# A change to a kernel

A Trainium2 kernel in Tile. Each change is traced through the code before it is run; then its result is given, and at the end why.

## The inputs

From the reference program:

~~~python
kernel_name = 'mk_prb_d1_jaxref_r4_a6d52a'
~~~

The reference program's inputs, by name, type and shape:

~~~text
L0_attn_x: float32 [1, 4096, 256]
L0_attn_Wq: float32 [256, 256]
L0_attn_bq: float32 [256]
L0_attn_Wk: float32 [256, 256]
L0_attn_bk: float32 [256]
L0_attn_Wv: float32 [256, 256]
L0_attn_bv: float32 [256]
L0_attn_Wo: float32 [256, 256]
L0_attn_bo: float32 [256]
L0_attn_gamma: float32 [256]
L0_attn_beta: float32 [256]
L0_attn_W1: float32 [256, 1024]
L0_attn_b1: float32 [1024]
L0_attn_W2: float32 [1024, 256]
L0_attn_b2: float32 [256]
L0_ffn_gate_w: float32 [8, 256]
L0_ffn_gate_b: float32 [8]
L0_ffn_up_w: float32 [8, 816, 256]
L0_ffn_up_b: float32 [8, 816]
L0_ffn_gp_w: float32 [8, 816, 256]
L0_ffn_gp_b: float32 [8, 816]
L0_ffn_down_w: float32 [8, 256, 816]
L0_ffn_down_b: float32 [8, 256]
~~~

## The kernel

This version passes the check below.

~~~python
from contextlib import ExitStack
import concourse.bass as bass
import concourse.tile as tile
from concourse import mybir
from concourse.masks import make_identity
from concourse._compat import with_exitstack
F32 = mybir.dt.float32
AF = mybir.ActivationFunctionType
ALU = mybir.AluOpType
AX = mybir.AxisListType
PSUM = bass.MemoryType.PSUM
P = 128
S = 4096
D = 256
DC = D // P
H = 8
DH = D // H
WIN = 64
F1 = 1024
FC1 = F1 // P
E = 8
FE = 816
FCE = -(-FE // P)
NT = S // P
G = 512
NG = S // G
TG = G // P
EPS = 1e-5
MASKED = -1e30
LOWEST = -3e38
@with_exitstack
def block_kernel(ctx: ExitStack, tc: tile.TileContext, a: dict, out: bass.AP):
    nc = tc.nc
    const = ctx.enter_context(tc.tile_pool(name="const", bufs=1))
    small = ctx.enter_context(tc.tile_pool(name="small", bufs=2))
    accp = ctx.enter_context(tc.tile_pool(name="accp", bufs=1))
    wexp = ctx.enter_context(tc.tile_pool(name="wexp", bufs=2))
    acc = [accp.tile([P, TG, D], F32, tag=f"acc{g}", name=f"acc{g}") for g in range(NG)]
    for g in range(NG):
        nc.sync.dma_start(
            out=acc[g],
            in_=a["x"][g * G : (g + 1) * G, :].rearrange("(t p) d -> p t d", p=P),
        )
    xnT = accp.tile([P, DC, S + 2 * WIN], F32, tag="xnT", name="xnT")
    nc.gpsimd.memset(xnT[:, :, 0:WIN], 0.0)
    nc.gpsimd.memset(xnT[:, :, S + WIN :], 0.0)
    ident = const.tile([P, P], F32, tag="ident", name="ident")
    make_identity(nc, ident)
    def column(name, n):
        t = const.tile([P, n], F32, tag=name, name=name)
        nc.scalar.dma_start(out=t, in_=a[name])
        return t
    def row(name, n=D):
        t = const.tile([P, n], F32, tag=name, name=name)
        nc.scalar.dma_start(out=t, in_=a[name].partition_broadcast(P))
        return t
    def matrix(pool, name, n, chunks):
        t = pool.tile([P, chunks, n], F32, tag=name, name=name)
        nc.scalar.dma_start(out=t, in_=a[name].rearrange("(c p) n -> p c n", p=P))
        return t
    gate_w = matrix(const, "gate_w", E, DC)
    gate_b = row("gate_b", E)
    bq, bk = column("bq", DC), column("bk", DC)
    bv, bo = row("bv"), row("bo")
    gamma, beta = row("gamma"), row("beta")
    b1 = column("b1", FC1)
    up_b, gp_b = column("up_b", E * FCE), column("gp_b", E * FCE)
    tail_b = const.tile([E + 1, D], F32, tag="tail_b", name="tail_b")
    nc.scalar.dma_start(out=tail_b[0:E, :], in_=a["down_b"])
    nc.scalar.dma_start(out=tail_b[E : E + 1, :], in_=a["b2"])
    comb = const.tile([P, NT, E + 1], F32, tag="comb", name="comb")
    nc.vector.memset(comb, 1.0)
    def bcast(ap, n, at):
        shape = list(ap.shape)
        shape.insert(at, n)
        return ap.unsqueeze(at).to_broadcast(shape)
    def rstd_of(mv, n, name):
        ve = small.tile([P, n], F32, tag=f"ve{n}", name=f"ve_{name}")
        nc.vector.tensor_scalar(ve, mv[:, :, 1], EPS, None, ALU.add)
        y = small.tile([P, n], F32, tag=f"y{n}", name=f"y_{name}")
        nc.scalar.activation(y, ve, AF.Sqrt)
        nc.vector.reciprocal(y, y)
        t = small.tile([P, n], F32, tag=f"t{n}", name=f"t_{name}")
        nc.vector.tensor_tensor(t, y, y, ALU.mult)
        nc.vector.tensor_tensor(t, t, ve, ALU.mult)
        nc.vector.tensor_scalar(t, t, -0.5, 1.5, ALU.mult, ALU.add)
        r = small.tile([P, n], F32, tag=f"r{n}", name=f"r_{name}")
        nc.vector.tensor_tensor(r, y, t, ALU.mult)
        return r
    def moments(mv, x, name):
        st = small.tile([P, 6], F32, tag="st", name=f"st_{name}")
        nc.vector.bn_stats(st, x)
        nc.vector.bn_aggr(mv, st)
    def load_expert(e):
        gw = wexp.tile([P, DC, FE], F32, tag="gw", name=f"gw{e}")
        uw = wexp.tile([P, DC, FE], F32, tag="uw", name=f"uw{e}")
        dw = wexp.tile([P, FCE, D], F32, tag="dw", name=f"dw{e}")
        nc.sync.dma_start(out=gw, in_=a["gp_w"][e].rearrange("(c p) f -> p c f", p=P))
        nc.sync.dma_start(out=uw, in_=a["up_w"][e].rearrange("(c p) f -> p c f", p=P))
        whole = FE // P
        nc.sync.dma_start(
            out=dw[:, 0:whole, :],
            in_=a["down_w"][e, 0 : whole * P, :].rearrange("(c p) d -> p c d", p=P),
        )
        nc.sync.dma_start(out=dw[0 : FE - whole * P, whole, :], in_=a["down_w"][e, whole * P :, :])
        return gw, uw, dw
    with tc.tile_pool(name="xnp", bufs=1) as xnp:
        xn = [xnp.tile([P, TG, D], F32, tag=f"xn{g}", name=f"xn{g}") for g in range(NG)]
        mv2 = xnp.tile([P, NT, 2], F32, tag="mv2", name="mv2")
        with ExitStack() as att:
            wqkv = att.enter_context(tc.tile_pool(name="wqkv", bufs=1))
            kv = att.enter_context(tc.tile_pool(name="kv", bufs=2))
            Wq, Wk = matrix(wqkv, "Wq", D, DC), matrix(wqkv, "Wk", D, DC)
            Wv, Wo = matrix(wqkv, "Wv", D, DC), matrix(wqkv, "Wo", D, DC)
            mask = wqkv.tile([P, 4, 2 * P], F32, tag="mask", name="mask")
            nc.gpsimd.memset(mask, 0.0)
            for kind in range(4):
                def keep(base, step, channel, m=mask[:, kind, :]):
                    nc.gpsimd.affine_select(
                        out=m,
                        in_=m,
                        compare_op=ALU.is_ge,
                        fill=MASKED,
                        base=base,
                        pattern=[[step, 2 * P]],
                        channel_multiplier=channel,
                    )
                keep(0, 1, -1)
                keep(2 * WIN, -1, 1)
                if kind == 0:
                    keep(-WIN, 1, 0)
                if kind == 3:
                    keep(2 * P - WIN - 1, -1, 0)
            with (
                tc.tile_pool(name="ps1", bufs=4, space=PSUM) as ps1,
                tc.tile_pool(name="route", bufs=1) as route,
            ):
                for g in range(NG):
                    mv = small.tile([P, TG, 2], F32, tag="mv", name=f"mv{g}")
                    for t in range(TG):
                        moments(mv[:, t, :], acc[g][:, t, :], f"a{g}_{t}")
                    r = rstd_of(mv, TG, f"a{g}")
                    for t in range(TG):
                        nc.vector.tensor_scalar(
                            xn[g][:, t, :],
                            acc[g][:, t, :],
                            mv[:, t, 0:1],
                            r[:, t : t + 1],
                            ALU.subtract,
                            ALU.mult,
                        )
                    for c in range(DC):
                        pt = ps1.tile([P, G], F32, tag="pt", name=f"ptx{g}_{c}")
                        for t in range(TG):
                            nc.tensor.transpose(
                                pt[:, t * P : (t + 1) * P],
                                xn[g][:, t, c * P : (c + 1) * P],
                                ident,
                            )
                        to = xnT[:, c, WIN + g * G : WIN + (g + 1) * G]
                        if c % 2:
                            nc.scalar.copy(to, pt)
                        else:
                            nc.vector.tensor_copy(to, pt)
                    nc.gpsimd.tensor_tensor(xn[g], xn[g], bcast(bo, TG, 1), ALU.add)
                pl = ps1.tile([P, NT, E], F32, tag="pl", name="pl", bufs=1)
                for t in range(NT):
                    for c in range(DC):
                        nc.tensor.matmul(
                            pl[:, t, :],
                            xnT[:, c, WIN + t * P : WIN + (t + 1) * P],
                            gate_w[:, c, :],
                            start=(c == 0),
                            stop=(c == DC - 1),
                        )
                idx = route.tile([P, NT, E], F32, tag="idx", name="idx")
                for e in range(E):
                    nc.gpsimd.memset(idx[:, :, e : e + 1], float(e - E))
                def cube(name):
                    return route.tile([P, NT, E], F32, tag=name, name=name)
                def col(name):
                    return route.tile([P, NT], F32, tag=name, name=name)
                def wide(t):
                    return bcast(t, E, 2)
                lg = cube("lg")
                nc.vector.tensor_tensor(lg, pl, bcast(gate_b, NT, 1), ALU.add)
                m1 = col("m1")
                nc.vector.tensor_reduce(m1, lg, AX.X, ALU.max)
                sc = cube("sc")
                nc.vector.tensor_tensor(sc, lg, wide(m1), ALU.subtract)
                nc.scalar.activation(sc, sc, AF.Exp)
                z = col("z")
                nc.vector.tensor_reduce(z, sc, AX.X, ALU.add)
                nc.vector.reciprocal(z, z)
                nc.vector.tensor_tensor(sc, sc, wide(z), ALU.mult)
                def largest(name, values, most):
                    hot = cube(name)
                    nc.vector.tensor_tensor(hot, values, wide(most), ALU.is_equal)
                    nc.vector.tensor_tensor(hot, hot, idx, ALU.mult)
                    first = col(f"{name}i")
                    nc.vector.tensor_reduce(first, hot, AX.X, ALU.min)
                    nc.vector.tensor_tensor(hot, hot, wide(first), ALU.is_equal)
                    return hot
                hot1 = largest("hot1", lg, m1)
                rest = cube("rest")
                nc.vector.tensor_scalar(rest, hot1, LOWEST, None, ALU.mult)
                nc.vector.tensor_tensor(rest, rest, lg, ALU.add)
                m2 = col("m2")
                nc.vector.tensor_reduce(m2, rest, AX.X, ALU.max)
                hot2 = largest("hot2", rest, m2)
                nc.vector.tensor_tensor(hot1, hot1, hot2, ALU.add)
                nc.vector.tensor_tensor(sc, sc, hot1, ALU.mult)
                tot = col("tot")
                nc.vector.tensor_reduce(tot, sc, AX.X, ALU.add)
                nc.vector.tensor_scalar(tot, tot, 1e-20, None, ALU.add)
                nc.vector.reciprocal(tot, tot)
                nc.vector.tensor_tensor(comb[:, :, 0:E], sc, wide(tot), ALU.mult)
            pss = att.enter_context(tc.tile_pool(name="pss", bufs=2, space=PSUM))
            psm = att.enter_context(tc.tile_pool(name="psm", bufs=2, space=PSUM))
            pso = att.enter_context(tc.tile_pool(name="pso", bufs=2, space=PSUM))
            sp = att.enter_context(tc.tile_pool(name="sp", bufs=3))
            def bank(name):
                return psm.tile([P, G], F32, tag="bank", name=name)
            def project(w, lo, n, name):
                for c in range(DC):
                    pb = bank(f"{name}_{c}")
                    for k in range(DC):
                        nc.tensor.matmul(
                            pb[:, 0:n],
                            w[:, k, c * P : (c + 1) * P],
                            xnT[:, k, lo : lo + n],
                            start=(k == 0),
                            stop=(k == DC - 1),
                        )
                    yield c, pb
            def keys(j):
                lo = j * G
                n = min(G, S + 2 * WIN - lo)
                kt = kv.tile([P, DC, G], F32, tag="kt", name=f"kt{j}", bufs=3)
                for c, pb in project(Wk, lo, n, f"k{j}"):
                    nc.scalar.activation(
                        kt[:, c, 0:n], pb[:, 0:n], AF.Identity, bias=bk[:, c : c + 1]
                    )
                return kt
            def queries(g):
                qt = kv.tile([P, DC, G], F32, tag="qt", name=f"qt{g}")
                for c, pb in project(Wq, WIN + g * G, G, f"q{g}"):
                    nc.vector.tensor_scalar(
                        qt[:, c, :], pb, bq[:, c : c + 1], float(DH) ** -0.5, ALU.add, ALU.mult
                    )
                return qt
            def values(b):
                vt = kv.tile([P, H, DH + 1], F32, tag="vt", name=f"vt{b}", bufs=8)
                pb = bank(f"v{b}")
                for k in range(DC):
                    nc.tensor.matmul(
                        pb[:, 0:D],
                        xnT[:, k, b * P : (b + 1) * P],
                        Wv[:, k, :],
                        start=(k == 0),
                        stop=(k == DC - 1),
                    )
                nc.gpsimd.memset(vt[:, :, DH : DH + 1], 1.0)
                nc.vector.tensor_tensor(
                    vt[:, :, 0:DH],
                    pb[:, 0:D].rearrange("p (h d) -> p h d", h=H),
                    bv.rearrange("p (h d) -> p h d", h=H),
                    ALU.add,
                )
                return vt
            kts, vts = {0: keys(0)}, {0: values(0)}
            def scores(i, hp, qt):
                ps = pss.tile([P, 2, 2, 2 * P], F32, tag="ps", name=f"ps{i}_{hp}")
                for j in range(2):
                    b = i + j
                    spans = [(b, 2)] if b % TG < TG - 1 else [(b, 1), (b + 1, 1)]
                    for first, n in spans:
                        for hh in range(2):
                            h = 2 * hp + hh
                            c, r0 = h // 4, (h % 4) * DH
                            at = (first - b) * P
                            k0 = (first % TG) * P
                            q0 = (b % TG) * P
                            nc.tensor.matmul(
                                ps[:, hh, j, at : at + n * P],
                                qt[r0 : r0 + DH, c, q0 : q0 + P],
                                kts[first // TG][r0 : r0 + DH, c, k0 : k0 + n * P],
                                start=True,
                                stop=True,
                            )
                kind = 0 if i == 0 else 2 if i == NT - 2 else 1
                pr = sp.tile([P, 4, 2 * P], F32, tag="pr", name=f"pr{i}_{hp}")
                for hh in range(2):
                    nc.vector.tensor_tensor(
                        pr[:, 2 * hh : 2 * hh + 2, :], ps[:, hh, :, :], mask[:, kind : kind + 2, :], ALU.add
                    )
                nm = sp.tile([P, 4], F32, tag="nm", name=f"nm{i}_{hp}")
                nc.vector.tensor_reduce(nm, pr, AX.X, ALU.max, negate=True)
                for n in range(4):
                    nc.scalar.activation(
                        pr[:, n, :], pr[:, n, :], AF.Exp, bias=nm[:, n : n + 1]
                    )
                return pr
            def weigh(i, hp, pr, os):
                for hh in range(2):
                    h = 2 * hp + hh
                    pb = bank(f"pT{i}_{h}")
                    for n in range(4):
                        j, k = n // 2, n % 2
                        nc.tensor.transpose(
                            pb[:, n * P : (n + 1) * P],
                            pr[:, 2 * hh + j, k * P : (k + 1) * P],
                            ident,
                        )
                    prT = sp.tile([P, G], F32, tag="prT", name=f"prT{i}_{h}")
                    if hh:
                        nc.scalar.copy(prT, pb)
                    else:
                        nc.vector.tensor_copy(prT, pb)
                    for n in range(4):
                        j, k = n // 2, n % 2
                        nc.tensor.matmul(
                            os[j][:, h, :],
                            prT[:, n * P : (n + 1) * P],
                            vts[i + j + k][:, h, :],
                            start=(k == 0),
                            stop=(k == 1),
                        )
            def finish(i, po):
                g, t = i // TG, i % TG
                rec = sp.tile([P, H], F32, tag="rec", name=f"rec{i}")
                nc.vector.reciprocal(rec, po[:, :, DH])
                o = sp.tile([P, D], F32, tag="o", name=f"o{i}", bufs=2)
                nc.vector.tensor_tensor(
                    o.rearrange("p (h d) -> p h d", h=H),
                    po[:, :, 0:DH],
                    bcast(rec, DH, 2),
                    ALU.mult,
                )
                pb = bank(f"oTp{i}")
                for c in range(DC):
                    nc.tensor.transpose(
                        pb[:, c * P : (c + 1) * P], o[:, c * P : (c + 1) * P], ident
                    )
                oT = sp.tile([P, DC, P], F32, tag="oT", name=f"oT{i}", bufs=2)
                nc.scalar.copy(oT, pb[:, 0:D].rearrange("p (c q) -> p c q", c=DC))
                pw = bank(f"wo{i}")
                for c in range(DC):
                    nc.tensor.matmul(
                        pw[:, 0:D], oT[:, c, :], Wo[:, c, :], start=(c == 0), stop=(c == DC - 1)
                    )
                nc.vector.tensor_tensor(xn[g][:, t, :], pw[:, 0:D], xn[g][:, t, :], ALU.add)
                moments(mv2[:, i, :], xn[g][:, t, :], f"b{i}")
            ahead = None
            for g in range(NG):
                kts[g + 1] = keys(g + 1)
                qt = queries(g)
                for b in range(g * TG + 1, (g + 1) * TG + 1):
                    vts[b] = values(b)
                for i in range(g * TG, (g + 1) * TG, 2):
                    os = [
                        pso.tile([P, H, DH + 1], F32, tag="po", name=f"po{i + j}") for j in range(2)
                    ]
                    for hp in range(H // 2):
                        pr = scores(i, hp, qt)
                        if ahead is not None:
                            weigh(*ahead)
                            if hp == 0:
                                for j in range(2):
                                    finish(i - 2 + j, ahead[3][j])
                        ahead = (i, hp, pr, os)
            weigh(*ahead)
            for j in range(2):
                finish(NT - 2 + j, ahead[3][j])
        psg = ctx.enter_context(tc.tile_pool(name="psg", bufs=2, space=PSUM))
        experts = [load_expert(0), load_expert(1)]
        with ExitStack() as ffn:
            wf = ffn.enter_context(tc.tile_pool(name="wf", bufs=1))
            hf = ffn.enter_context(tc.tile_pool(name="hf", bufs=2))
            W1, W2 = matrix(wf, "W1", F1, DC), matrix(wf, "W2", D, FC1)
            r2 = rstd_of(mv2, NT, "b")
            def hidden(g):
                x2 = xn[g]
                for t in range(TG):
                    i = g * TG + t
                    nc.vector.tensor_scalar(
                        x2[:, t, :],
                        x2[:, t, :],
                        mv2[:, i, 0:1],
                        r2[:, i : i + 1],
                        ALU.subtract,
                        ALU.mult,
                    )
                nc.vector.tensor_tensor(x2, x2, bcast(gamma, TG, 1), ALU.mult)
                nc.gpsimd.tensor_tensor(x2, x2, bcast(beta, TG, 1), ALU.add)
                nc.gpsimd.tensor_tensor(acc[g], acc[g], x2, ALU.add)
                x2T = hf.tile([P, DC, G], F32, tag="x2T", name=f"x2T{g}")
                for c in range(DC):
                    pt = psg.tile([P, G], F32, tag="t", name=f"pt2_{g}_{c}")
                    for t in range(TG):
                        nc.tensor.transpose(
                            pt[:, t * P : (t + 1) * P], x2[:, t, c * P : (c + 1) * P], ident
                        )
                    nc.vector.tensor_copy(x2T[:, c, :], pt)
                pc = psg.tile([P, G], F32, tag="t", name=f"pc{g}")
                for t in range(TG):
                    nc.tensor.transpose(
                        pc[0 : E + 1, t * P : (t + 1) * P], comb[:, g * TG + t, :], ident
                    )
                cT = hf.tile([E + 1, G], F32, tag="cT", name=f"cT{g}")
                nc.vector.tensor_copy(cT, pc[0 : E + 1, :])
                hT = hf.tile([P, FC1, G], F32, tag="hT", name=f"hf{g}")
                for f in range(FC1):
                    ph = psg.tile([P, G], F32, tag="gu"[f % 2], name=f"ph{g}_{f}")
                    for c in range(DC):
                        nc.tensor.matmul(
                            ph,
                            W1[:, c, f * P : (f + 1) * P],
                            x2T[:, c, :],
                            start=(c == 0),
                            stop=(c == DC - 1),
                        )
                    nc.scalar.activation(hT[:, f, :], ph, AF.Gelu, bias=b1[:, f : f + 1])
                return cT, hT
            def second(g, cT, hT):
                for t in range(TG):
                    q = slice(t * P, (t + 1) * P)
                    pd = psg.tile([P, D], F32, tag="d", name=f"pd{g}_{t}")
                    nc.tensor.matmul(pd, cT[:, q], tail_b, start=True, stop=False)
                    for f in range(FC1):
                        nc.tensor.matmul(
                            pd, hT[:, f, q], W2[:, f, :], start=False, stop=(f == FC1 - 1)
                        )
                    nc.vector.tensor_tensor(acc[g][:, t, :], pd, acc[g][:, t, :], ALU.add)
            before = None
            for g in range(NG):
                now = (g, *hidden(g))
                if before is not None:
                    second(*before)
                before = now
            second(*before)
    he = ctx.enter_context(tc.tile_pool(name="he", bufs=2))
    tp = ctx.enter_context(tc.tile_pool(name="tp", bufs=3))
    def glu(e, g, gw, uw):
        hT = he.tile([P, FCE, G], F32, tag="hT", name=f"he{e}_{g}")
        cols = slice(WIN + g * G, WIN + (g + 1) * G)
        for f in range(FCE):
            n = min(P, FE - f * P)
            fs = slice(f * P, f * P + n)
            pg = psg.tile([P, G], F32, tag="g", name=f"pg{e}_{g}_{f}")
            pu = psg.tile([P, G], F32, tag="u", name=f"pu{e}_{g}_{f}")
            for p, w in ((pg, gw), (pu, uw)):
                for c in range(DC):
                    nc.tensor.matmul(
                        p[0:n, :], w[:, c, fs], xnT[:, c, cols], start=(c == 0), stop=(c == DC - 1)
                    )
            at = e * FCE + f
            gs = tp.tile([P, G], F32, tag="gs", name=f"gs{e}_{g}_{f}")
            nc.scalar.activation(gs[0:n, :], pg[0:n, :], AF.Identity, bias=gp_b[0:n, at : at + 1])
            zz = tp.tile([P, G], F32, tag="zz", name=f"zz{e}_{g}_{f}")
            nc.vector.scalar_tensor_tensor(
                zz[0:n, :], pu[0:n, :], up_b[0:n, at : at + 1], gs[0:n, :], ALU.add, ALU.mult
            )
            nc.scalar.activation(hT[0:n, f, :], zz[0:n, :], AF.Silu)
        return hT
    def down(e, g, hT, dw):
        for t in range(TG):
            pd = psg.tile([P, D], F32, tag="d", name=f"pe{e}_{g}_{t}")
            for f in range(FCE):
                n = min(P, FE - f * P)
                nc.tensor.matmul(
                    pd,
                    hT[0:n, f, t * P : (t + 1) * P],
                    dw[0:n, f, :],
                    start=(f == 0),
                    stop=(f == FCE - 1),
                )
            nc.vector.scalar_tensor_tensor(
                acc[g][:, t, :],
                pd,
                comb[:, g * TG + t, e : e + 1],
                acc[g][:, t, :],
                ALU.mult,
                ALU.add,
            )
        if e == E - 1:
            nc.sync.dma_start(
                out=out[g * G : (g + 1) * G, :].rearrange("(t p) d -> p t d", p=P), in_=acc[g]
            )
    before = None
    for e in range(E):
        if e >= len(experts):
            experts.append(load_expert(e))
        gw, uw, dw = experts[e]
        for g in range(NG):
            now = (e, g, glu(e, g, gw, uw), dw)
            if before is not None:
                down(*before)
            before = now
    down(*before)
def kernel(**inputs):
    import numpy as np
    import concourse.bacc as bacc
    from concourse.bass_utils import run_bass_kernel_spmd
    v = {k.replace("L0_attn_", "").replace("L0_ffn_", ""): np.asarray(x) for k, x in inputs.items()}
    def chunks(b, n):
        b = b.reshape(-1, n)
        b = np.pad(b, ((0, 0), (0, -n % P)))
        return b.reshape(-1, P).T
    laid = {
        "x": v["x"].reshape(S, D),
        "Wq": v["Wq"],
        "Wk": v["Wk"],
        "Wv": v["Wv"],
        "Wo": v["Wo"],
        "W1": v["W1"],
        "W2": v["W2"],
        "bq": chunks(v["bq"], D),
        "bk": chunks(v["bk"], D),
        "bv": v["bv"],
        "bo": v["bo"],
        "gamma": v["gamma"],
        "beta": v["beta"],
        "b1": chunks(v["b1"], F1),
        "b2": v["b2"].reshape(1, D),
        "gate_w": v["gate_w"].T,
        "gate_b": v["gate_b"],
        "up_w": v["up_w"].transpose(0, 2, 1),
        "up_b": chunks(v["up_b"], FE),
        "gp_w": v["gp_w"].transpose(0, 2, 1),
        "gp_b": chunks(v["gp_b"], FE),
        "down_w": v["down_w"].transpose(0, 2, 1),
        "down_b": v["down_b"],
    }
    nc = bacc.Bacc("TRN2", target_bir_lowering=False, num_devices=1)
    arrays, args = {}, {}
    for name, x in laid.items():
        x = np.ascontiguousarray(x)
        arrays[f"in_{name}"] = x
        args[name] = nc.dram_tensor(
            f"in_{name}", x.shape, mybir.dt.from_np(x.dtype), kind="ExternalInput"
        ).ap()
    out = nc.dram_tensor("out_0", (S, D), F32, kind="ExternalOutput").ap()
    with tile.TileContext(nc) as tc:
        block_kernel(tc, args, out)
    r = run_bass_kernel_spmd(nc, [arrays], core_ids=[0])
    return r.results[0]["out_0"].reshape(1, S, D)
~~~

## The check

Each version is built for the chip and then run in the instruction-level simulator with its race detector on. The run must end, and the outputs must be finite and agree with the reference within bounds. A version can fail by a data race, a semaphore race, a deadlock, NaN or inf, wrong values, a read of memory that it has not written, or a refusal by the build. The simulator fills memory that was never written with NaN and refuses most reads of bytes that still belong to an earlier tile. Tile gives a tile its slot at its first write; tiles of one tag take their slots in the order in which the code first writes them, while other ready work may be reordered; a deadlock over slots is found when the kernel is built.

## Change 1, to the kernel above

~~~diff
--- before.py
+++ after.py
@@ -5,6 +5,7 @@
 from concourse.masks import make_identity
 from concourse._compat import with_exitstack
 F32 = mybir.dt.float32
+I32 = mybir.dt.int32
 AF = mybir.ActivationFunctionType
 ALU = mybir.AluOpType
 AX = mybir.AxisListType
@@ -25,6 +26,12 @@
 G = 512
 NG = S // G
 TG = G // P
+B = 2 * P
+TB = B // P
+BLOCKS = (2 * S - E) // B + E
+MOST = S // B
+GW, UW, DW, BW = 0, DC * FE, 2 * DC * FE, 2 * DC * FE + FCE * D
+EW = BW + 2 * FCE
 EPS = 1e-5
 MASKED = -1e30
 LOWEST = -3e38
@@ -33,17 +40,14 @@
     nc = tc.nc
     const = ctx.enter_context(tc.tile_pool(name="const", bufs=1))
     small = ctx.enter_context(tc.tile_pool(name="small", bufs=2))
-    accp = ctx.enter_context(tc.tile_pool(name="accp", bufs=1))
     wexp = ctx.enter_context(tc.tile_pool(name="wexp", bufs=2))
-    acc = [accp.tile([P, TG, D], F32, tag=f"acc{g}", name=f"acc{g}") for g in range(NG)]
-    for g in range(NG):
-        nc.sync.dma_start(
-            out=acc[g],
-            in_=a["x"][g * G : (g + 1) * G, :].rearrange("(t p) d -> p t d", p=P),
-        )
-    xnT = accp.tile([P, DC, S + 2 * WIN], F32, tag="xnT", name="xnT")
-    nc.gpsimd.memset(xnT[:, :, 0:WIN], 0.0)
-    nc.gpsimd.memset(xnT[:, :, S + WIN :], 0.0)
+    dram = ctx.enter_context(tc.tile_pool(name="dram", bufs=1, space=bass.MemoryType.DRAM))
+    sent = dram.tile([BLOCKS * B, D], F32, tag="sent", name="sent")
+    done = dram.tile([BLOCKS * B, D], F32, tag="done", name="done")
+    def tokens_out(g):
+        return out[g * G : (g + 1) * G, :].rearrange("(t p) d -> p t d", p=P)
+    def tokens(name, g):
+        return a[name][g * G : (g + 1) * G, :].rearrange("(t p) d -> p t d", p=P)
     ident = const.tile([P, P], F32, tag="ident", name="ident")
     make_identity(nc, ident)
     def column(name, n):
@@ -64,12 +68,14 @@
     bv, bo = row("bv"), row("bo")
     gamma, beta = row("gamma"), row("beta")
     b1 = column("b1", FC1)
-    up_b, gp_b = column("up_b", E * FCE), column("gp_b", E * FCE)
     tail_b = const.tile([E + 1, D], F32, tag="tail_b", name="tail_b")
     nc.scalar.dma_start(out=tail_b[0:E, :], in_=a["down_b"])
     nc.scalar.dma_start(out=tail_b[E : E + 1, :], in_=a["b2"])
     comb = const.tile([P, NT, E + 1], F32, tag="comb", name="comb")
     nc.vector.memset(comb, 1.0)
+    slot = [const.tile([P, NT], I32, tag=f"slot{k}", name=f"slot{k}") for k in range(2)]
+    share = [const.tile([P, NT], F32, tag=f"share{k}", name=f"share{k}") for k in range(2)]
+    expert = const.tile([P, BLOCKS], I32, tag="expert", name="expert")
     def bcast(ap, n, at):
         shape = list(ap.shape)
         shape.insert(at, n)
@@ -91,24 +97,14 @@
         st = small.tile([P, 6], F32, tag="st", name=f"st_{name}")
         nc.vector.bn_stats(st, x)
         nc.vector.bn_aggr(mv, st)
-    def load_expert(e):
-        gw = wexp.tile([P, DC, FE], F32, tag="gw", name=f"gw{e}")
-        uw = wexp.tile([P, DC, FE], F32, tag="uw", name=f"uw{e}")
-        dw = wexp.tile([P, FCE, D], F32, tag="dw", name=f"dw{e}")
-        nc.sync.dma_start(out=gw, in_=a["gp_w"][e].rearrange("(c p) f -> p c f", p=P))
-        nc.sync.dma_start(out=uw, in_=a["up_w"][e].rearrange("(c p) f -> p c f", p=P))
-        whole = FE // P
-        nc.sync.dma_start(
-            out=dw[:, 0:whole, :],
-            in_=a["down_w"][e, 0 : whole * P, :].rearrange("(c p) d -> p c d", p=P),
-        )
-        nc.sync.dma_start(out=dw[0 : FE - whole * P, whole, :], in_=a["down_w"][e, whole * P :, :])
-        return gw, uw, dw
     with tc.tile_pool(name="xnp", bufs=1) as xnp:
         xn = [xnp.tile([P, TG, D], F32, tag=f"xn{g}", name=f"xn{g}") for g in range(NG)]
         mv2 = xnp.tile([P, NT, 2], F32, tag="mv2", name="mv2")
         with ExitStack() as att:
             wqkv = att.enter_context(tc.tile_pool(name="wqkv", bufs=1))
+            xnT = wqkv.tile([P, DC, S + 2 * WIN], F32, tag="xnT", name="xnT")
+            nc.gpsimd.memset(xnT[:, :, 0:WIN], 0.0)
+            nc.gpsimd.memset(xnT[:, :, S + WIN :], 0.0)
             kv = att.enter_context(tc.tile_pool(name="kv", bufs=2))
             Wq, Wk = matrix(wqkv, "Wq", D, DC), matrix(wqkv, "Wk", D, DC)
             Wv, Wo = matrix(wqkv, "Wv", D, DC), matrix(wqkv, "Wo", D, DC)
@@ -133,17 +129,20 @@
                     keep(2 * P - WIN - 1, -1, 0)
             with (
                 tc.tile_pool(name="ps1", bufs=4, space=PSUM) as ps1,
+                tc.tile_pool(name="xin", bufs=2) as xin,
                 tc.tile_pool(name="route", bufs=1) as route,
             ):
                 for g in range(NG):
+                    x = xin.tile([P, TG, D], F32, tag="x", name=f"x{g}")
+                    nc.sync.dma_start(out=x, in_=tokens("x", g))
                     mv = small.tile([P, TG, 2], F32, tag="mv", name=f"mv{g}")
                     for t in range(TG):
-                        moments(mv[:, t, :], acc[g][:, t, :], f"a{g}_{t}")
+                        moments(mv[:, t, :], x[:, t, :], f"a{g}_{t}")
                     r = rstd_of(mv, TG, f"a{g}")
                     for t in range(TG):
                         nc.vector.tensor_scalar(
                             xn[g][:, t, :],
-                            acc[g][:, t, :],
+                            x[:, t, :],
                             mv[:, t, 0:1],
                             r[:, t : t + 1],
                             ALU.subtract,
@@ -162,7 +161,6 @@
                             nc.scalar.copy(to, pt)
                         else:
                             nc.vector.tensor_copy(to, pt)
-                    nc.gpsimd.tensor_tensor(xn[g], xn[g], bcast(bo, TG, 1), ALU.add)
                 pl = ps1.tile([P, NT, E], F32, tag="pl", name="pl", bufs=1)
                 for t in range(NT):
                     for c in range(DC):
@@ -208,13 +206,115 @@
                 m2 = col("m2")
                 nc.vector.tensor_reduce(m2, rest, AX.X, ALU.max)
                 hot2 = largest("hot2", rest, m2)
-                nc.vector.tensor_tensor(hot1, hot1, hot2, ALU.add)
-                nc.vector.tensor_tensor(sc, sc, hot1, ALU.mult)
+                both = cube("both")
+                nc.vector.tensor_tensor(both, hot1, hot2, ALU.add)
+                nc.vector.tensor_tensor(sc, sc, both, ALU.mult)
                 tot = col("tot")
                 nc.vector.tensor_reduce(tot, sc, AX.X, ALU.add)
                 nc.vector.tensor_scalar(tot, tot, 1e-20, None, ALU.add)
                 nc.vector.reciprocal(tot, tot)
                 nc.vector.tensor_tensor(comb[:, :, 0:E], sc, wide(tot), ALU.mult)
+                PAD = NT // 2
+                run = [
+                    route.tile([P, PAD + NT, E], F32, tag=f"run{k}", name=f"run{k}")
+                    for k in range(2)
+                ]
+                for k in range(2):
+                    nc.gpsimd.memset(run[k][:, 0:PAD, :], 0.0)
+                nc.vector.tensor_copy(run[0][:, PAD:, :], both)
+                step, at = 1, 0
+                while step < NT:
+                    nc.vector.tensor_tensor(
+                        run[1 - at][:, PAD:, :],
+                        run[at][:, PAD:, :],
+                        run[at][:, PAD - step : PAD + NT - step, :],
+                        ALU.add,
+                    )
+                    step, at = 2 * step, 1 - at
+                upto = run[at]
+                count = ps1.tile([P, 2, E], F32, tag="count", name="count", bufs=1)
+                below = route.tile([P, P], F32, tag="below", name="below")
+                ones = route.tile([P, P], F32, tag="ones", name="ones")
+                nc.gpsimd.memset(ones, 1.0)
+                nc.gpsimd.memset(below, 1.0)
+                nc.gpsimd.affine_select(
+                    out=below,
+                    in_=below,
+                    compare_op=ALU.is_gt,
+                    fill=0.0,
+                    base=0,
+                    pattern=[[1, P]],
+                    channel_multiplier=-1,
+                )
+                for k, m in enumerate((below, ones)):
+                    nc.tensor.matmul(
+                        count[:, k, :], m, upto[:, PAD + NT - 1, :], start=True, stop=True
+                    )
+                edge = route.tile([P, MOST], F32, tag="edge", name="edge")
+                for k in range(MOST):
+                    nc.gpsimd.memset(edge[:, k : k + 1], float(k * B))
+                counts = route.tile([P, 2, E], F32, tag="counts", name="counts")
+                nc.vector.tensor_copy(counts, count)
+                more = route.tile([P, E, MOST], F32, tag="more", name="more")
+                nc.vector.tensor_tensor(
+                    more, bcast(counts[:, 1, :], MOST, 2), bcast(edge, E, 1), ALU.is_gt
+                )
+                ends = [
+                    route.tile([P, E + E], F32, tag=f"ends{k}", name=f"ends{k}") for k in range(2)
+                ]
+                for k in range(2):
+                    nc.gpsimd.memset(ends[k][:, 0:E], 0.0)
+                nc.vector.tensor_reduce(ends[0][:, E:], more, AX.X, ALU.add)
+                step, at = 1, 0
+                while step < E:
+                    nc.vector.tensor_tensor(
+                        ends[1 - at][:, E:],
+                        ends[at][:, E:],
+                        ends[at][:, E - step : 2 * E - step],
+                        ALU.add,
+                    )
+                    step, at = 2 * step, 1 - at
+                end = ends[at]
+                base = route.tile([P, E], F32, tag="base", name="base")
+                nc.vector.scalar_tensor_tensor(
+                    base, end[:, E - 1 : 2 * E - 1], float(B), counts[:, 0, :], ALU.mult, ALU.add
+                )
+                place = cube("place")
+                nc.vector.tensor_tensor(place, upto[:, PAD:, :], both, ALU.subtract)
+                nc.vector.tensor_tensor(place, place, bcast(base, NT, 1), ALU.add)
+                for k, hot in enumerate((hot1, hot2)):
+                    at_k = cube(f"at{k}")
+                    nc.vector.tensor_tensor(at_k, hot, place, ALU.mult)
+                    slot_f = col(f"slot_f{k}")
+                    nc.vector.tensor_reduce(slot_f, at_k, AX.X, ALU.add)
+                    nc.vector.tensor_copy(slot[k], slot_f)
+                    of_k = cube(f"of{k}")
+                    nc.vector.tensor_tensor(of_k, hot, comb[:, :, 0:E], ALU.mult)
+                    nc.vector.tensor_reduce(share[k], of_k, AX.X, ALU.add)
+                number = route.tile([P, BLOCKS], F32, tag="number", name="number")
+                for k in range(BLOCKS):
+                    nc.gpsimd.memset(number[:, k : k + 1], float(k))
+                ended = route.tile([P, BLOCKS, E - 1], F32, tag="ended", name="ended")
+                nc.vector.tensor_tensor(
+                    ended,
+                    bcast(number, E - 1, 2),
+                    bcast(end[:, E : 2 * E - 1], BLOCKS, 1),
+                    ALU.is_ge,
+                )
+                expert_f = route.tile([P, BLOCKS], F32, tag="expert_f", name="expert_f")
+                nc.vector.tensor_reduce(expert_f, ended, AX.X, ALU.add)
+                nc.vector.tensor_copy(expert, expert_f)
+                for g in range(NG):
+                    for t in range(TG):
+                        i = g * TG + t
+                        for k in range(2):
+                            nc.gpsimd.indirect_dma_start(
+                                out=sent,
+                                out_offset=bass.IndirectOffsetOnAxis(ap=slot[k][:, i : i + 1], axis=0),
+                                in_=xn[g][:, t, :],
+                                in_offset=None,
+                            )
+                    nc.gpsimd.tensor_tensor(xn[g], xn[g], bcast(bo, TG, 1), ALU.add)
             pss = att.enter_context(tc.tile_pool(name="pss", bufs=2, space=PSUM))
             psm = att.enter_context(tc.tile_pool(name="psm", bufs=2, space=PSUM))
             pso = att.enter_context(tc.tile_pool(name="pso", bufs=2, space=PSUM))
@@ -373,13 +473,90 @@
             for j in range(2):
                 finish(NT - 2 + j, ahead[3][j])
         psg = ctx.enter_context(tc.tile_pool(name="psg", bufs=2, space=PSUM))
-        experts = [load_expert(0), load_expert(1)]
+        with ExitStack() as moe:
+            he = moe.enter_context(tc.tile_pool(name="he", bufs=2))
+            tp = moe.enter_context(tc.tile_pool(name="tp", bufs=3))
+            def begin(b):
+                e = nc.sync.value_load(expert[0:1, b : b + 1], min_val=0, max_val=E - 1)
+                w = wexp.tile([P, EW], F32, tag="w", name=f"w{b}")
+                nc.sync.dma_start(
+                    out=w, in_=a["experts"][bass.ds(e, 1), :, :].rearrange("e p n -> p (e n)")
+                )
+                x = he.tile([P, TB, D], F32, tag="xs", name=f"xs{b}")
+                nc.sync.dma_start(
+                    out=x, in_=sent[b * B : (b + 1) * B, :].rearrange("(t p) d -> p t d", p=P)
+                )
+                pt = psg.tile([P, DC, B], F32, tag="t", name=f"pts{b}")
+                for c in range(DC):
+                    for t in range(TB):
+                        nc.tensor.transpose(
+                            pt[:, c, t * P : (t + 1) * P], x[:, t, c * P : (c + 1) * P], ident
+                        )
+                xT = he.tile([P, DC, B], F32, tag="xsT", name=f"xsT{b}")
+                nc.vector.tensor_copy(xT, pt)
+                return w, xT
+            def glu(b, w, xT):
+                hT = he.tile([P, FCE, B], F32, tag="hT", name=f"he{b}")
+                for f in range(FCE):
+                    n = min(P, FE - f * P)
+                    pg = psg.tile([P, B], F32, tag="g", name=f"pg{b}_{f}")
+                    pu = psg.tile([P, B], F32, tag="u", name=f"pu{b}_{f}")
+                    for p, at in ((pg, GW), (pu, UW)):
+                        for c in range(DC):
+                            lo = at + c * FE + f * P
+                            nc.tensor.matmul(
+                                p[0:n, :],
+                                w[:, lo : lo + n],
+                                xT[:, c, :],
+                                start=(c == 0),
+                                stop=(c == DC - 1),
+                            )
+                    gb, ub = BW + f, BW + FCE + f
+                    gs = tp.tile([P, B], F32, tag="gs", name=f"gs{b}_{f}")
+                    nc.scalar.activation(
+                        gs[0:n, :], pg[0:n, :], AF.Identity, bias=w[0:n, gb : gb + 1]
+                    )
+                    zz = tp.tile([P, B], F32, tag="zz", name=f"zz{b}_{f}")
+                    nc.vector.scalar_tensor_tensor(
+                        zz[0:n, :], pu[0:n, :], w[0:n, ub : ub + 1], gs[0:n, :], ALU.add, ALU.mult
+                    )
+                    nc.scalar.activation(hT[0:n, f, :], zz[0:n, :], AF.Silu)
+                return hT
+            def down(b, w, hT):
+                y = he.tile([P, TB, D], F32, tag="y", name=f"y{b}")
+                for t in range(TB):
+                    pd = psg.tile([P, D], F32, tag="d", name=f"pe{b}_{t}")
+                    for f in range(FCE):
+                        n = min(P, FE - f * P)
+                        nc.tensor.matmul(
+                            pd,
+                            hT[0:n, f, t * P : (t + 1) * P],
+                            w[0:n, DW + f * D : DW + (f + 1) * D],
+                            start=(f == 0),
+                            stop=(f == FCE - 1),
+                        )
+                    nc.vector.tensor_copy(y[:, t, :], pd)
+                nc.scalar.dma_start(
+                    out=done[b * B : (b + 1) * B, :].rearrange("(t p) d -> p t d", p=P), in_=y
+                )
+            before = None
+            for b in range(BLOCKS):
+                w, xT = begin(b)
+                now = (b, w, glu(b, w, xT))
+                if before is not None:
+                    down(*before)
+                before = now
+            down(*before)
         with ExitStack() as ffn:
             wf = ffn.enter_context(tc.tile_pool(name="wf", bufs=1))
             hf = ffn.enter_context(tc.tile_pool(name="hf", bufs=2))
+            accp = ffn.enter_context(tc.tile_pool(name="accp", bufs=3))
+            got = ffn.enter_context(tc.tile_pool(name="got", bufs=8))
             W1, W2 = matrix(wf, "W1", F1, DC), matrix(wf, "W2", D, FC1)
             r2 = rstd_of(mv2, NT, "b")
             def hidden(g):
+                acc = accp.tile([P, TG, D], F32, tag="acc", name=f"acc{g}")
+                nc.sync.dma_start(out=acc, in_=tokens("x", g))
                 x2 = xn[g]
                 for t in range(TG):
                     i = g * TG + t
@@ -393,7 +570,7 @@
                     )
                 nc.vector.tensor_tensor(x2, x2, bcast(gamma, TG, 1), ALU.mult)
                 nc.gpsimd.tensor_tensor(x2, x2, bcast(beta, TG, 1), ALU.add)
-                nc.gpsimd.tensor_tensor(acc[g], acc[g], x2, ALU.add)
+                nc.gpsimd.tensor_tensor(acc, acc, x2, ALU.add)
                 x2T = hf.tile([P, DC, G], F32, tag="x2T", name=f"x2T{g}")
                 for c in range(DC):
                     pt = psg.tile([P, G], F32, tag="t", name=f"pt2_{g}_{c}")
@@ -421,8 +598,8 @@
                             stop=(c == DC - 1),
                         )
                     nc.scalar.activation(hT[:, f, :], ph, AF.Gelu, bias=b1[:, f : f + 1])
-                return cT, hT
-            def second(g, cT, hT):
+                return acc, cT, hT
+            def second(g, acc, cT, hT):
                 for t in range(TG):
                     q = slice(t * P, (t + 1) * P)
                     pd = psg.tile([P, D], F32, tag="d", name=f"pd{g}_{t}")
@@ -431,7 +608,20 @@
                         nc.tensor.matmul(
                             pd, hT[:, f, q], W2[:, f, :], start=False, stop=(f == FC1 - 1)
                         )
-                    nc.vector.tensor_tensor(acc[g][:, t, :], pd, acc[g][:, t, :], ALU.add)
+                    nc.vector.tensor_tensor(acc[:, t, :], pd, acc[:, t, :], ALU.add)
+                    i = g * TG + t
+                    for k in range(2):
+                        y = got.tile([P, D], F32, tag="got", name=f"got{i}_{k}")
+                        nc.gpsimd.indirect_dma_start(
+                            out=y,
+                            out_offset=None,
+                            in_=done,
+                            in_offset=bass.IndirectOffsetOnAxis(ap=slot[k][:, i : i + 1], axis=0),
+                        )
+                        nc.vector.scalar_tensor_tensor(
+                            acc[:, t, :], y, share[k][:, i : i + 1], acc[:, t, :], ALU.mult, ALU.add
+                        )
+                nc.sync.dma_start(out=tokens_out(g), in_=acc)
             before = None
             for g in range(NG):
                 now = (g, *hidden(g))
@@ -439,65 +629,6 @@
                     second(*before)
                 before = now
             second(*before)
-    he = ctx.enter_context(tc.tile_pool(name="he", bufs=2))
-    tp = ctx.enter_context(tc.tile_pool(name="tp", bufs=3))
-    def glu(e, g, gw, uw):
-        hT = he.tile([P, FCE, G], F32, tag="hT", name=f"he{e}_{g}")
-        cols = slice(WIN + g * G, WIN + (g + 1) * G)
-        for f in range(FCE):
-            n = min(P, FE - f * P)
-            fs = slice(f * P, f * P + n)
-            pg = psg.tile([P, G], F32, tag="g", name=f"pg{e}_{g}_{f}")
-            pu = psg.tile([P, G], F32, tag="u", name=f"pu{e}_{g}_{f}")
-            for p, w in ((pg, gw), (pu, uw)):
-                for c in range(DC):
-                    nc.tensor.matmul(
-                        p[0:n, :], w[:, c, fs], xnT[:, c, cols], start=(c == 0), stop=(c == DC - 1)
-                    )
-            at = e * FCE + f
-            gs = tp.tile([P, G], F32, tag="gs", name=f"gs{e}_{g}_{f}")
-            nc.scalar.activation(gs[0:n, :], pg[0:n, :], AF.Identity, bias=gp_b[0:n, at : at + 1])
-            zz = tp.tile([P, G], F32, tag="zz", name=f"zz{e}_{g}_{f}")
-            nc.vector.scalar_tensor_tensor(
-                zz[0:n, :], pu[0:n, :], up_b[0:n, at : at + 1], gs[0:n, :], ALU.add, ALU.mult
-            )
-            nc.scalar.activation(hT[0:n, f, :], zz[0:n, :], AF.Silu)
-        return hT
-    def down(e, g, hT, dw):
-        for t in range(TG):
-            pd = psg.tile([P, D], F32, tag="d", name=f"pe{e}_{g}_{t}")
-            for f in range(FCE):
-                n = min(P, FE - f * P)
-                nc.tensor.matmul(
-                    pd,
-                    hT[0:n, f, t * P : (t + 1) * P],
-                    dw[0:n, f, :],
-                    start=(f == 0),
-                    stop=(f == FCE - 1),
-                )
-            nc.vector.scalar_tensor_tensor(
-                acc[g][:, t, :],
-                pd,
-                comb[:, g * TG + t, e : e + 1],
-                acc[g][:, t, :],
-                ALU.mult,
-                ALU.add,
-            )
-        if e == E - 1:
-            nc.sync.dma_start(
-                out=out[g * G : (g + 1) * G, :].rearrange("(t p) d -> p t d", p=P), in_=acc[g]
-            )
-    before = None
-    for e in range(E):
-        if e >= len(experts):
-            experts.append(load_expert(e))
-        gw, uw, dw = experts[e]
-        for g in range(NG):
-            now = (e, g, glu(e, g, gw, uw), dw)
-            if before is not None:
-                down(*before)
-            before = now
-    down(*before)
 def kernel(**inputs):
     import numpy as np
     import concourse.bacc as bacc
@@ -507,6 +638,19 @@
         b = b.reshape(-1, n)
         b = np.pad(b, ((0, 0), (0, -n % P)))
         return b.reshape(-1, P).T
+    def rows(m, n):
+        m = np.pad(m, ((0, 0), (0, -m.shape[1] % P), (0, 0)))
+        return m.reshape(E, -1, P, n).transpose(0, 2, 1, 3).reshape(E, P, -1)
+    experts = np.concatenate(
+        [
+            rows(v["gp_w"].transpose(0, 2, 1), FE),
+            rows(v["up_w"].transpose(0, 2, 1), FE),
+            rows(v["down_w"].transpose(0, 2, 1), D),
+            rows(v["gp_b"][:, :, None], 1),
+            rows(v["up_b"][:, :, None], 1),
+        ],
+        axis=2,
+    )
     laid = {
         "x": v["x"].reshape(S, D),
         "Wq": v["Wq"],
@@ -525,11 +669,7 @@
         "b2": v["b2"].reshape(1, D),
         "gate_w": v["gate_w"].T,
         "gate_b": v["gate_b"],
-        "up_w": v["up_w"].transpose(0, 2, 1),
-        "up_b": chunks(v["up_b"], FE),
-        "gp_w": v["gp_w"].transpose(0, 2, 1),
-        "gp_b": chunks(v["gp_b"], FE),
-        "down_w": v["down_w"].transpose(0, 2, 1),
+        "experts": experts,
         "down_b": v["down_b"],
     }
     nc = bacc.Bacc("TRN2", target_bir_lowering=False, num_devices=1)
~~~

### Trace

1. The hunks, in order.
- Constants: `I32`, `B` = 256, `TB` = 2, `BLOCKS` = (8192 - 8)//256 + 8 = 39, `MOST` = 16, and the weight offsets `GW`, `UW`, `DW`, `BW`, `EW`.
- Setup: `acc` and the long-lived `xnT` go. DRAM tiles `sent` and `done`, each [9984, 256], arrive.
- Const: `up_b` and `gp_b` go; `slot`, `share` and `expert` arrive. `load_expert` goes.
- Attention: `xnT` moves to `wqkv`; x streams through `xin` (2 slots); the `bo` add moves later.
- Router: prefix counts (`run`, `count`, `ends`), places, slots, block experts, then 64 indirect scatters into `sent`.
- New expert loop over 39 blocks: `begin`, `glu`, `down`, with PSUM tags t, g, u, d.
- FFN: `acc` becomes a 3-slot tile; `got` gathers from `done`; the output store moves to `second`.
- Old expert loop removed. The host packs `experts`.

2. Constants and packing. `DC * FE` = 1632, so `UW` = 1632, `DW` = 3264, `BW` = 3264 + 7*256 = 5056 and `EW` = 5070. On the host, `rows` gives gate 2*816 = 1632, up 1632, down padded from 816 to 896 rows giving 7*256 = 1792, and biases 7 + 7. The total is 5070, and the order matches. For f = 6, n = 48 and `lo` = 1632 + 816 + 768 = 3216, ending at 3264, inside the up part. This closes.

3. Space. The weights take 20280 bytes per slot, against 6528 + 6528 + 7168 = 20224 before. Const grows only by small tiles, while 32768 bytes of `acc` go and `xnT` now dies with attention. `route` grows by roughly 12 KiB and `xin` adds 8 KiB, less than the removed `acc`. PSUM in the router is 4 (`pt`) + `pl` + `count` = 6 banks. `psg` has 4 tags by 2 = 8 banks; `pts` is 2*256 fp32 = one bank exactly. Space closes.

4. Prefix over tiles. `run[0]` holds `both` after 16 zero columns. Steps 1, 2, 4, 8, 16 read from `PAD - step`; the last reads columns 0 to 31, within 48. After five swaps `at` = 1, and `upto` = `run[1]`, inclusive. Both pads are set to 0.0 by `memset(run[k][:, 0:PAD, :], 0.0)`. This closes.

5. Counts. `below` keeps 1.0 where column - partition > 0, so as stationary operand it sums partitions p < m. `ones` gives totals. The two matmuls write disjoint columns of one bank, each with `start=True`; nothing accumulates afterwards, so the cleared bits described in the Trainium skill's PSUM page do no harm. The read is a whole-tile VectorE copy on the tracked tile. This closes.

6. Block ends. `more` counts k with count > 256k for k = 0 to 15, the ceiling of count/256, right up to 4096. Steps 1, 2, 4 over E = 8 give inclusive ends in `ends[1]`. `end[:, E - 1 : 2 * E - 1]` begins with a zero pad column, so it is exclusive. `base` adds the count in lower partitions; `place` adds `upto - both`. Each token-choice therefore has a unique slot. The worst sum of ceilings is (8192 + 8*255)/256 = 39.97, so 39 blocks suffice, and the largest index is below 9984. All values are exact in fp32. No out-of-bounds index follows.

7. `expert` for a block counts the first seven ends at or below its number: 0 to 7, within `max_val=E - 1`. Blocks past the last end get 7, a legal expert. The router's `hot1` is kept whole because `both` takes the sum. `share` picks normalised weights from `comb`, whose ninth column stays 1.0 for `b2`. This closes.

8. Scatter order. `in_=xn[g][:, t, :]` must hold xn before `bo`; the GpSimd add comes after both scatters in program order, and the tile dependency makes it wait for those reads. `finish` later adds onto xn with `bo`, as before. GpSimd is the engine named by the Trainium skill's DMA page for indirect transfers, and indices within one scatter are unique. This closes.

9. Who writes every row of `sent` before `begin` reads it? The only writers are the indirect scatters: 32 tiles by 2 choices by 128 rows = 8192 rows. `sent` has 9984 rows, so 1792 rows have no writer for any routing. No memset or DMA fills `sent` first.

10. Are those rows read? `for b in range(BLOCKS)` runs all 39 blocks, and `begin` loads `sent[b * B : (b + 1) * B, :]` whole. Every row 0 to 9983 is read. An expert with 1000 choices, say, fills 4 blocks but leaves 24 rows unwritten in its last one; trailing blocks may be wholly unwritten. By the stated rule those bytes are NaN. There is no earlier tile in these bytes.

11. What follows from the NaN rows? x is transposed through the PE. The Trainium skill's TensorE page gives this as `out = in.T @ identity`. Were the product formed literally, NaN times 0 would spread a NaN row to all 128 columns of its transpose, reaching real tokens in the same tile. If the transpose merely moves values, NaN stays in the columns of padding tokens, passes `glu` into hT, and reaches `y` and `done` rows that no slot index gathers. Then the outputs could remain finite, but PE, VectorE and ScalarE still handle NaN on the way. Nothing masks these columns.

12. Remaining places. `done` is written whole by the 39 block stores, and gathers read it through the tracked DRAM tile. `down` is delayed by one block: at block b, `w` for b takes the second slot while b-1 is still live, and block b+1 waits for `down(b-1)`, emitted earlier. Two slots suffice. `y`, `xs` and `xsT` fit the same way. `acc` has 3 slots with at most two live groups. `got` is read straight after its gather. The output store follows all four t of `acc`. No cycle shows.

13. Weighing. Layout, indices, space and slot rotation close. The one fault is certain under the check's fill rule: 1792 unwritten rows of `sent` are loaded and enter arithmetic. It should appear as non-finite values in the expert path, first at the load or transpose of a partly filled block. Classification as an unwritten read is the near alternative; since the simulator fills such memory with NaN, the non-finite value is the expected symptom.

Verdict before the run: it produces NaN or inf (chance of passing: 12 in 100).

### Result

The version produced NaN or inf.

~~~text
NonfiniteError: sent_66 has 14848 nan elements, 22.65625%
~~~

## Trying a fix

Step 9 found this fault. The 14848 NaN elements of `sent_66` are 58 rows of `D` = 256, and 22.65625% of 65536 elements, one 256-row block. A repair can write all 9984 rows of `sent` before the scatters; filling there also covers every trailing block.

~~~diff
--- before.py
+++ after.py
@@ -305,4 +305,11 @@
                 nc.vector.tensor_reduce(expert_f, ended, AX.X, ALU.add)
                 nc.vector.tensor_copy(expert, expert_f)
+                blank = route.tile([P, TB, D], F32, tag="blank", name="blank")
+                nc.gpsimd.memset(blank, 0.0)
+                for b in range(BLOCKS):
+                    nc.sync.dma_start(
+                        out=sent[b * B : (b + 1) * B, :].rearrange("(t p) d -> p t d", p=P),
+                        in_=blank,
+                    )
                 for g in range(NG):
                     for t in range(TG):
~~~

The 39 fills write every row of `sent`, and the scatters then replace the 8192 routed rows. Padding rows hold zeros, which stay finite through `glu` and are never gathered. `blank` adds 2048 bytes per partition to `route`, within a roughly summed 182 KiB. The risks are the order between fills and scatters, which rests on tracking of the DRAM tile, and a later fault in the gathers or the output that the NaN stop hid. Chance of passing: 82 in 100.

The patched version passed the check.

The run confirms that 39 zero fills ahead of the scatters cure the unwritten read, and it shows neither a race between fills and scatters nor a later fault; the patched version was not run on a chip. Filling all 9984 rows is enough but not the only repair: only the 1792 rows that no scatter writes lacked a writer, and which rows those are is known only from the routing. The whole change is kept. Each scatter now waits for fills, and 8192 of the 9984 rows are written twice. `blank` depends on no routing result, so the fills could also stand before the router.

## Why change 1 failed

The deciding rule is the check's: memory never written is filled with NaN, so a buffer loaded by whole blocks needs a writer for every row. Before the change the experts read `xnT`, whose two edges were set by `memset` and whose middle was filled by the copies out of `pt`; the experts read only that middle.

On a chip the leftovers are whatever DRAM held (not run). Finite leftovers stay in ungathered rows. Leftover NaN could reach real tokens if the fp32 transpose multiplies by the identity, as the Trainium skill's TensorE page writes it; whether it does for NaN was not tested here.

The trace in hindsight. The forecast of the trace was right, and by the real cause. Steps 9 and 10 decided it, and both hold. The result settles step 13's "at the load or transpose": the message names `sent` itself, so the load was caught. It also settles the choice left there between an unwritten read and a non-finite value. Step 11's question, whether NaN crosses the transpose into real tokens, rested on two readings and stays open, since the run stopped earlier. The trace named no second fault, and the patched version passes with the layout, slots and rotation it had closed.

To carry over. When a change scatters rows into a padded buffer and later loads whole blocks, compare rows written with rows read; padding that no index gathers still needs a writer before the block load.
